# A change to a kernel

A Trainium2 kernel in Tile for eight cores. Each change is traced through the code before it is run; then its result is given, and at the end why.

## The inputs

From the reference program:

~~~python
kernel_name = 'mk_adaln_d1_jaxref_r8_395dfc'
_drawn_inputs = setup_float32
def setup_float32(seed: int=0):
    np.random.seed(seed)
    _w = jnp.asarray
    def _L0_attn_setup():
        import jax, jax.numpy as jnp
        import numpy as np
        HEADS = 16
        KV_HEADS = 4
        DIM_HEAD = 64
        SCALE = DIM_HEAD ** (-0.5)
        def _rotate_half(x):
            x1, x2 = jnp.split(x, 2, axis=-1)
            return jnp.concatenate((-x2, x1), axis=-1)
        def _rope_freqs(n, d):
            inv_freq = 1.0 / 10000.0 ** (jnp.arange(0, d, 2, dtype=jnp.float32) / d)
            freqs = jnp.einsum('i,j->ij', jnp.arange(n, dtype=jnp.float32), inv_freq)
            return jnp.concatenate((freqs, freqs), axis=-1)
        key = jax.random.key(0)
        ks = jax.random.split(key, 4)
        b, n, dim = (2, 256, 128)
        inner = HEADS * DIM_HEAD
        s = dim ** (-0.5)
        return {'x': jax.random.normal(ks[0], (b, n, dim), jnp.float32), 'Wq': jax.random.normal(ks[1], (dim, inner), jnp.float32) * s, 'Wkv': jax.random.normal(ks[2], (dim, DIM_HEAD * KV_HEADS * 2), jnp.float32) * s, 'Wo': jax.random.normal(ks[3], (inner, dim), jnp.float32) * s, 'bo': jnp.zeros((dim,), jnp.float32)}
    _L0_attn_in = _L0_attn_setup()
    def _L0_ffn_setup():
        import jax, jax.numpy as jnp
        import numpy as np
        def _binarize(w):
            alpha = jax.lax.stop_gradient(jnp.mean(jnp.abs(w), axis=1, keepdims=True))
            bw = alpha * jnp.sign(w)
            return w + jax.lax.stop_gradient(bw - w)
        key = jax.random.key(0)
        k1, k2, k3, k4, k5 = jax.random.split(key, 5)
        D, H = (128, 512)
        x = jax.random.normal(k1, (64, 196, D), dtype=jnp.float32)
        w1 = jax.random.normal(k2, (H, D), dtype=jnp.float32) * 0.02
        b1 = jax.random.normal(k3, (H,), dtype=jnp.float32) * 0.02
        w2 = jax.random.normal(k4, (D, H), dtype=jnp.float32) * 0.02
        b2 = jax.random.normal(k5, (D,), dtype=jnp.float32) * 0.02
        return {'x': x, 'w1': w1, 'b1': b1, 'w2': w2, 'b2': b2}
    _L0_ffn_in = _L0_ffn_setup()
    _L0_c = _w((lambda *s: np.random.randn(*s).astype(np.float32) * 0.05)(16, 128))
    _L0_wmod = _w((lambda *s: np.random.randn(*s).astype(np.float32) * 0.05)(128, 6 * 128) * 128 ** (-0.5))
    _d = {'L0_attn_x': _L0_attn_in['x'], 'L0_attn_Wq': _L0_attn_in['Wq'], 'L0_attn_Wkv': _L0_attn_in['Wkv'], 'L0_attn_Wo': _L0_attn_in['Wo'], 'L0_attn_bo': _L0_attn_in['bo'], 'L0_ffn_w1': _L0_ffn_in['w1'], 'L0_ffn_b1': _L0_ffn_in['b1'], 'L0_ffn_w2': _L0_ffn_in['w2'], 'L0_ffn_b2': _L0_ffn_in['b2'], 'L0_c': _L0_c, 'L0_wmod': _L0_wmod}
    _x0 = _d['L0_attn_x']
    _d['L0_attn_x'] = jax.random.normal(jax.random.fold_in(jax.random.key(0), 1), (16, 256, 128), dtype=_x0.dtype)
    del _x0
    return _d
def setup_float32(seed=0):
    import zlib
    import numpy as np
    out = dict(_drawn_inputs(seed))
    spreads = {'L0_attn_bo': (0.0, 0.325)}
    factors = {'L0_ffn_w1': 6.708, 'L0_ffn_b1': 8.0, 'L0_ffn_w2': 6.502, 'L0_ffn_b2': 8.0}
    for name, (base, spread) in spreads.items():
        noise = np.random.default_rng([zlib.crc32(name.encode()), seed]).standard_normal(out[name].shape)
        drawn = base * np.exp(spread * noise) if base else spread * noise
        out[name] = jnp.asarray(drawn.astype(out[name].dtype))
    for name, factor in factors.items():
        out[name] = (out[name] * factor).astype(out[name].dtype)
    return out
def setup_inputs():
    return {k: jnp.asarray(v).astype(jnp.bfloat16) for k, v in setup_float32(0).items()}
~~~

## The kernel

This version passes the check below.

~~~python
import numpy as np
import ml_dtypes
import concourse.bass as bass
import concourse.tile as tile
from concourse import mybir
from concourse.libnrt import (
    PhysicalAddress,
    get_dma_mask_from_physical,
    logical_to_physical_core_id,
)
AF = mybir.ActivationFunctionType
OP = mybir.AluOpType
BF = mybir.dt.bfloat16
F32 = mybir.dt.float32
AX = mybir.AxisListType
EPS = 1e-5
LO, HI = 1e-20, 1e20
ET = mybir.EngineType
ORDER = """
stat0:V mex:A msl:V mm:P fl0:P rs0:A xn0:V mcp:V gate:G dga:G cb1:G tx0:P fl2:P fl3:P ht0:V q0.1:P ra0.1:A
stat1:V rs1:A sg2:A q0.0:P r0.0:V fl1:P u0_0:P ur0_0:V u0_1:P ur0_1:V u0_23:P ur0_23:V gap:P gabc:A q1.1:P
ra1.1:A q1.0:P r1.0:V q2.1:P r2.1:V sg1:A kp0_23:P xn1:G tx1:P ht1:V q2.0:P r2.0:V kc0_23:A s2.1.1:P e2.1.1:A
q3.1:P r3.1:V rg0.1:G q3.0:P ra3.0:A rg3.0:G ab1:V al:G q4.0:P ra4.0:A rg4.0:G s2.1.0:P e2.1.0:A u1_23:P
ur1_23:V u1_01:P ur1_01:V s3.1.0:P e3.1.0:A q7.0:P r7.0:V s3.1.1:P e3.1.1:A kp1_23:P kc1_23:V s3.0.1:P
e3.0.1:A ab2:V ag:G vp0:P vc0:A s3.0.0:P e3.0.0:A q6.0:P r6.0:V s2.0.1:P e2.0.1:A vp1:P vc1:V p3.1:P rc3.1:V
rg1.1:G kp0_0:P kc0_0:A s2.0.0:P e2.0.0:A p3.0:P rc3.0:V nm3.0:V s7.0.0:P e7.0.0:A kp0_1:P kc0_1:V q5.0:P
r5.0:V s0.1.1:P e0.1.1:A q5.1:P r5.1:V s0.0.1:P e0.0.1:A p2.0:P rc2.0:V nm2.0:V s0.0.0:P e0.0.0:A w2a0:G
tw20:P cw20:V s0.1.0:P e0.1.0:A kp1_01:P kc1_01:V s1.0.0:P e1.0.0:A wog0:G q7.1:P r7.1:V s1.0.1:P e1.0.1:A
na3.1:A ng3.1:G p0.0:P rc0.0:V nm0.0:V s1.1.1:P e1.1.1:A s4.0.1:P e4.0.1:A q6.1:P r6.1:V q4.1:P r4.1:V
s1.1.0:P e1.1.0:A tw1:P s5.0.0:P e5.0.0:A p1.0:P rc1.0:V na1.0:A w2a1:G s5.0.1:P e5.0.1:A cw1:V p1.1:P rc1.1:V
na1.1:A s4.0.0:P e4.0.0:A tw21:P cw21:V p2.1:P rc2.1:V nm2.1:V s6.0.1:P e6.0.1:A p5.0:P rc5.0:V na5.0:A
t2.0+:P oc2.0+:V wog1:G s6.0.0:P e6.0.0:A p4.0:P s7.0.1:P e7.0.1:A ng1.1:G rc4.0:V nm4.0:V t2.1+:P oc2.1+:V
s7.1.0:P e7.1.0:A p6.0:P rc6.0:V nm6.0:V s5.1.0:P e5.1.0:A ng5.0:G t4.0+:P oc4.0+:V s4.1.0:P e4.1.0:A p0.1:P
s5.1.1:P e5.1.1:A ng1.0:G t0.0+:P oc0.0+:V p7.0:P rc7.0:V nm7.0:V s4.1.1:P e4.1.1:A bgd:G wb0:P wo2.0+:P
t1.1:P oc1.1:A s6.1.0:P e6.1.0:A rc0.1:V nm0.1:V p5.1:P rc5.1:V na5.1:A ng5.1:G s6.1.1:P e6.1.1:A t0.1:P
oc0.1:V p4.1:P rc4.1:V nm4.1:V s7.1.1:P e7.1.1:A tbl:A t6.0+:P oc6.0+:V wo0.0+:P st2_0:V pw0:G xc0:A p6.1:P
rc6.1:V nm6.1:V wb2:P wo6.0+:P wo4.0+:P p7.1:P rc7.1:V na7.1:A ng7.1:G t4.1+:P oc4.1+:A st2_2:V pw2:G xc2:A
wb1:P wo1.1:P wo2.1+:P wo0.1:P hb2:P h2_0:V t2_0:P fb0:P st2_1:V xc1:A pw1:G hh0:V wb3:P wo4.1+:P t6.1+:P
h2_1:G ck:V hb0:P hp0:P h2_2:V oc6.1+:V t2_2:P wo6.1+:P hh2:V t2_1:P hp2:P st2_3:V pw3:G hh1:V gl0:A f0:P
fin0:V hb1:P xc3:A h2_3:V hp1:P bp:P bs:V fb2:P fb1:P gl2:A f2:P fin2:V hb3:P LOAD t2_3:P hh3:V gl1:A f1:P
fin1:V fb3:P IF hp3:P gl3:A f3:P fin3:V
""".split()
GUARD_ENGINES = [ET.PE, ET.Activation, ET.DVE, ET.Pool, ET.SP]
WARM = 13
TAILS = 3
COMPUTE = {ET.PE, ET.Activation, ET.DVE, ET.Pool}
def input_shard_spec():
    mesh = ("core_a", "core_b", "hbm")
    return {"L0_attn_x": (mesh, None, None), "L0_c": (mesh, None)}
def _consts():
    ident = np.eye(128, dtype=np.float32)
    fold = np.zeros((128, 128), np.float32)
    for m in range(128):
        d = m if m < 64 else (m - 64 + 32) % 64
        fold[d, m] = 1.0
        fold[64 + (d + 32) % 64, m] = 1.0
    freq = 1.0 / 10000.0 ** (np.arange(0, 64, 2, dtype=np.float32) / 64)
    pos = np.array([2 * p + c for c in range(2) for p in range(128)], np.float32)
    ang = np.concatenate([freq, freq])[:, None] * pos[None, :]
    sign = np.where(np.arange(64) < 32, 1.0, -1.0)[:, None]
    table = np.concatenate([np.cos(ang), sign * np.sin(ang)], 0)
    return np.concatenate([ident, fold, table], 1).astype(ml_dtypes.bfloat16)
def kernel(tc, ins, outs):
    nc = tc.nc
    x, cin = ins["L0_attn_x"], ins["L0_c"]
    wq, wkv, wo = ins["L0_attn_Wq"], ins["L0_attn_Wkv"], ins["L0_attn_Wo"]
    w1, w2 = ins["L0_ffn_w1"], ins["L0_ffn_w2"]
    out = outs[0]
    cdram = nc.inline_tensor(_consts(), name="adaln_consts")
    with (
        tc.sbuf_pool(name="cst", bufs=1) as cst,
        tc.sbuf_pool(name="wrk", bufs=2) as wrk,
        tc.psum_pool(name="ps_s", bufs=2) as ps_s,
        tc.psum_pool(name="ps_m", bufs=3) as ps_m,
        tc.psum_pool(name="ps_o", bufs=2) as ps_o,
        tc.psum_pool(name="ps_t", bufs=1) as ps_t,
    ):
        def T(shape, dt, name):
            return cst.tile(shape, dt, name=name)
        xb = [T([128, 2, 128], BF, f"x{b}") for b in range(2)]
        con = T([128, 512], BF, "con")
        cT = T([128, 2], BF, "cT")
        wmods = T([128, 768], BF, "wmods")
        wqs = [T([128, 4, 2, 64], BF, f"wqs{g}") for g in range(4)]
        wks = T([128, 4, 2, 64], BF, "wks")
        wvs = T([128, 256], BF, "wvs")
        wos = T([128, 8, 128], BF, "wos")
        w1s = T([128, 4, 128], BF, "w1s")
        w2s = T([128, 512], BF, "w2s")
        vec = T([128, 2], BF, "vec")
        b1c = T([128, 4], BF, "b1c")
        ones = T([128, 256], BF, "ones")
        epst = T([128, 1], F32, "epst")
        mhalf = T([128, 2], F32, "mhalf")
        ident, fold, rope = con[:, 0:128], con[:, 128:256], con[:, 256:512]
        def load_wq(eng, g, d):
            eng.dma_start(out=wqs[g][:, :, d, :], in_=wq[:, g * 256:(g + 1) * 256].rearrange("k (h e) -> k h e", h=4))
        def load_wk(eng, d):
            eng.dma_start(out=wks[:, :, d, :], in_=wkv[:, 0:256].rearrange("k (h e) -> k h e", h=4))
        nc.scalar.preload_act_table_set("natural_log_exp_and_others")
        nc.sync.dma_start(out=xb[0][:], in_=x[0].rearrange("(p c) d -> p c d", c=2))
        nc.scalar.dma_start(out=cT[:], in_=cin.rearrange("b d -> d b"), allow_slow_non_contiguous=True)
        nc.sync.dma_start(out=wmods[:], in_=ins["L0_wmod"][:, :])
        nc.scalar.dma_start(out=con[:], in_=cdram[:, :])
        load_wk(nc.sync, 0)
        load_wk(nc.scalar, 1)
        load_wq(nc.sync, 0, 0)
        load_wq(nc.sync, 0, 1)
        nc.gpsimd.dma_start(out=wvs[:], in_=wkv[:, 256:512])
        nc.gpsimd.dma_start(out=xb[1][:], in_=x[1].rearrange("(p c) d -> p c d", c=2))
        nc.gpsimd.dma_start(out=w1s[:], in_=w1.rearrange("(p c) d -> p c d", c=4))
        nc.gpsimd.dma_start(out=w2s[:], in_=w2[:, :])
        for g in (1, 2, 3):
            for d in range(2):
                load_wq(nc.sync, g, d)
        nc.sync.dma_start(out=wos[:], in_=wo.rearrange("(c p) d -> p c d", p=128))
        nc.sync.dma_start(out=vec[:, 0:1], in_=ins["L0_attn_bo"].rearrange("(p o) -> p o", o=1), allow_slow_non_contiguous=True)
        nc.sync.dma_start(out=vec[:, 1:2], in_=ins["L0_ffn_b2"].rearrange("(p o) -> p o", o=1), allow_slow_non_contiguous=True)
        nc.sync.dma_start(out=b1c[:], in_=ins["L0_ffn_b1"].rearrange("(p c) -> p c", c=4))
        ex = T([128, 2], F32, "ex")
        sc = T([128, 2], BF, "sc")
        mod = T([128, 6, 2], F32, "mod")
        ca1 = T([128, 2], F32, "ca1")
        cb1 = T([128, 2], F32, "cb1")
        xn = [T([128, 2, 128], BF, f"xn{b}") for b in range(2)]
        hT = [T([128, 256], BF, f"hT{b}") for b in range(2)]
        gcl = T([128, 2, 2], F32, "gcl")
        gt = T([128, 2, 2], F32, "gt")
        bgt = T([128, 2, 2], F32, "bgt")
        dg = T([128, 2, 3, 128], BF, "dg")
        gabc = T([128, 2, 128], BF, "gabc")
        wog = [T([128, 8, 128], BF, f"wog{b}") for b in range(2)]
        al = T([128, 5], F32, "al")
        ag = T([128, 2], F32, "ag")
        junk = T([128, 512], BF, "junk")
        sg1 = T([128, 4, 128], BF, "sg1")
        sg2 = T([128, 512], BF, "sg2")
        w1T = T([128, 512], BF, "w1T")
        w2T = [T([128, 4, 128], BF, f"w2T{b}") for b in range(2)]
        lg = [T([128, 2], F32, f"lg{b}") for b in range(2)]
        w2a = [T([128, 512], BF, f"w2a{b}") for b in range(2)]
        cl = T([128, 64], F32, "cl")
        bad = T([128, 64], BF, "bad")
        bs = T([1, 1], F32, "bs")
        flag = T([1, 1], mybir.dt.int32, "flag")
        kk = T([128, 8, 256], BF, "kk")
        va = T([128, 8, 2, 65], BF, "va")
        qs = T([128, 8, 2, 4, 128], BF, "qs")
        ob = T([128, 8, 2, 256], BF, "ob")
        oT = T([128, 8, 2, 2, 128], BF, "oT")
        rcs = T([128, 8, 2, 4], F32, "rcs")
        mv = [T([128, 2, 2], F32, f"mv{b}") for b in range(2)]
        st = [T([128, 2, 6], F32, f"st{b}") for b in range(2)]
        rs = [T([128, 2], F32, f"rs{b}") for b in range(2)]
        mvt = [T([128, 2], F32, f"mvt{j}") for j in range(4)]
        stt = [T([128, 6], F32, f"stt{j}") for j in range(4)]
        rst = [T([128, 1], F32, f"rst{j}") for j in range(4)]
        vet = [T([128, 1], F32, f"vet{j}") for j in range(4)]
        x1 = [T([128, 128], F32, f"x1{j}") for j in range(4)]
        h2 = [T([128, 128], BF, f"h2{j}") for j in range(4)]
        h2T = [T([128, 128], BF, f"h2T{j}") for j in range(4)]
        hg = [T([128, 4, 128], BF, f"hg{j}") for j in range(4)]
        land = T([128, 8, 512], BF, "land")
        fin = land[:, 0, :]
        ps = {}
        pTs = {}
        left = [4] * 4
        def copy(e, out, in_):
            if e == "A":
                nc.scalar.copy(out=out, in_=in_)
            else:
                nc.vector.tensor_copy(out=out, in_=in_)
        def op_stat(e, b):
            for c in range(2):
                nc.vector.bn_stats(out=st[b][:, c, :], in_=xb[b][:, c, :])
            for c in range(2):
                nc.vector.bn_aggr(out=mv[b][:, c, :], in_=st[b][:, c, :])
        def op_rs(e, b):
            nc.scalar.activation(out=lg[b][:], in_=mv[b][:, :, 1], func=AF.Ln, bias=epst[:, 0:1])
            nc.scalar.activation(out=rs[b][:], in_=lg[b][:], func=AF.Exp, scale=-0.5)
        def op_xn(e, b):
            eng = nc.gpsimd if e == "G" else nc.vector
            for c in range(2):
                eng.tensor_scalar(out=xn[b][:, c, :], in0=xb[b][:, c, :], scalar1=mv[b][:, c, 0:1], scalar2=rs[b][:, c:c + 1], op0=OP.subtract, op1=OP.mult)
        def op_tx(e, b):
            tp = ps["tx", b] = ps_t.tile([128, 256], BF, name="tp", tag="t")
            for c in range(2):
                nc.tensor.transpose(out=tp[:, c * 128:(c + 1) * 128], in_=xn[b][:, c, :], identity=ident)
        def op_ht(e, b):
            nc.vector.tensor_scalar(out=hT[b][:], in0=ps.pop(("tx", b))[:], scalar1=ca1[:, b:b + 1], scalar2=mod[:, 0, b:b + 1], op0=OP.mult, op1=OP.add)
        def op_mex(e):
            nc.scalar.activation(out=ex[:], in_=cT[:], func=AF.Exp, scale=-1.0)
        def op_msl(e):
            nc.vector.tensor_scalar_add(out=ex[:], in0=ex[:], scalar1=1.0)
            nc.vector.reciprocal(out=ex[:], in_=ex[:])
            nc.vector.tensor_mul(out=sc[:], in0=ex[:], in1=cT[:])
        def op_mm(e):
            mps = ps["mm"] = ps_t.tile([128, 6, 2], F32, name="mps", tag="t")
            for j in range(6):
                nc.tensor.matmul(out=mps[:, j, :], lhsT=wmods[:, j * 128:(j + 1) * 128], rhs=sc[:], start=True, stop=True)
        def op_mcp(e):
            mps = ps.pop("mm")
            nc.vector.tensor_scalar_add(out=ca1[:], in0=mps[:, 1, :], scalar1=1.0)
            nc.vector.tensor_copy(out=mod[:], in_=mps[:])
        def op_u(e, b, g0, n):
            u = ps["u", b, g0] = ps_m.tile([128, n, 256], F32, name="u", tag="m")
            for k in range(n):
                nc.tensor.matmul(out=u[:, k, :], lhsT=wks[:, g0 + k].rearrange("p d e -> p (d e)"), rhs=hT[b][:], start=True, stop=True)
        def op_ur(e, b, g0, n):
            ur = ps["ur", b, g0] = wrk.tile([128, n, 256], BF, name="ur", tag="ur", bufs=5)
            nc.vector.tensor_mul(out=ur[:], in0=ps.pop(("u", b, g0))[:], in1=rope.unsqueeze(1).to_broadcast([128, n, 256]))
        def op_kp(e, b, g0, n):
            kp = ps["kp", b, g0] = ps_m.tile([128, n, 256], F32, name="kp", tag="m")
            nc.tensor.matmul(out=kp[:], lhsT=fold, rhs=ps.pop(("ur", b, g0))[:], start=True, stop=True)
        def op_kc(e, b, g0, n):
            copy(e, kk[:, 4 * b + g0:4 * b + g0 + n, :], ps.pop(("kp", b, g0))[:])
        def op_vp(e, b):
            vp = ps["vp", b] = ps_m.tile([128, 2, 256], F32, name="vp", tag="m")
            for kc in range(2):
                nc.tensor.matmul(out=vp[:, kc, :], lhsT=hT[b][:, kc * 128:(kc + 1) * 128], rhs=wvs[:], start=True, stop=True)
        def op_vc(e, b):
            copy(e, va[:, 4 * b:4 * b + 4, :, 0:64], ps.pop(("vp", b))[:].rearrange("p k (g d) -> p g k d", g=4))
        def rope4(qc):
            return rope[:, qc * 128:(qc + 1) * 128].unsqueeze(1).to_broadcast([128, 4, 128])
        def op_q(e, bg, qc):
            b, g = divmod(bg, 4)
            qp = ps["q", bg, qc] = ps_m.tile([128, 4, 128], F32, name="qp", tag="m")
            for h in range(4):
                nc.tensor.matmul(out=qp[:, h, :], lhsT=wqs[g][:, h].rearrange("p d e -> p (d e)"), rhs=hT[b][:, qc * 128:(qc + 1) * 128], start=True, stop=True)
        def op_r(e, bg, qc):
            nc.vector.tensor_mul(out=qs[:, bg, qc], in0=ps.pop(("q", bg, qc))[:], in1=rope4(qc))
        def op_ra(e, bg, qc):
            qa = ps["qa", bg, qc] = wrk.tile([128, 4, 128], BF, name="qa", tag="qa", bufs=4)
            nc.scalar.copy(out=qa[:], in_=ps.pop(("q", bg, qc))[:])
        def op_rg(e, bg, qc):
            nc.gpsimd.tensor_mul(out=qs[:, bg, qc], in0=ps.pop(("qa", bg, qc))[:], in1=rope4(qc))
        def op_s(e, bg, qc, kc):
            if (bg, qc) not in pTs:
                pTs[bg, qc] = wrk.tile([128, 2, 4, 128], BF, name="pT", tag="pT", bufs=16)
            sp = ps["s", bg, qc, kc] = ps_s.tile([128, 512], F32, name="sp", tag="s")
            nc.tensor.matmul(out=sp[:], lhsT=kk[:, bg, kc * 128:(kc + 1) * 128], rhs=qs[:, bg, qc].rearrange("p h q -> p (h q)"), start=True, stop=True)
        def op_e(e, bg, qc, kc):
            nc.scalar.activation(out=pTs[bg, qc][:, kc].rearrange("p h q -> p (h q)"), in_=ps.pop(("s", bg, qc, kc))[:], func=AF.Exp, scale=0.125)
        def op_p(e, bg, qc):
            pT = pTs.pop((bg, qc))
            op = ps["p", bg, qc] = ps_o.tile([128, 4, 65], F32, name="op", tag="o")
            for h in range(4):
                for kc in range(2):
                    nc.tensor.matmul(out=op[:, h, :], lhsT=pT[:, kc, h, :], rhs=va[:, bg, kc, :], start=kc == 0, stop=kc == 1)
        def op_rc(e, bg, qc):
            nc.vector.reciprocal(out=rcs[:, bg, qc], in_=ps["p", bg, qc][:, :, 64])
        def op_nm(e, bg, qc):
            nc.vector.tensor_mul(
                out=ob[:, bg, qc].rearrange("p (h d) -> p h d", h=4),
                in0=ps.pop(("p", bg, qc))[:, :, 0:64], in1=rcs[:, bg, qc].unsqueeze(2).to_broadcast([128, 4, 64]))
        def op_na(e, bg, qc):
            oa = ps["oa", bg, qc] = wrk.tile([128, 4, 64], BF, name="oa", tag="oa", bufs=4)
            nc.scalar.copy(out=oa[:], in_=ps["p", bg, qc][:, :, 0:64])
        def op_ng(e, bg, qc):
            nc.gpsimd.tensor_mul(
                out=ob[:, bg, qc].rearrange("p (h d) -> p h d", h=4),
                in0=ps.pop(("oa", bg, qc))[:], in1=rcs[:, bg, qc].unsqueeze(2).to_broadcast([128, 4, 64]))
        def op_fl(e, n=1):
            warm = ps_o.tile([128, 256], F32, name="warm", tag="o")
            for _ in range(n):
                nc.tensor.matmul(out=warm[:], lhsT=ones[:, 0:128], rhs=ones[:], start=True, stop=True)
        def op_t(e, bg, n, qc):
            tp = ps["t", bg, qc] = ps_t.tile([128, n, 2, 128], BF, name="tp", tag="t")
            for k in range(n):
                for j in range(2):
                    nc.tensor.transpose(out=tp[:, k, j, :], in_=ob[:, bg + k, qc, j * 128:(j + 1) * 128], identity=ident)
        def op_oc(e, bg, n, qc):
            copy(e, oT[:, bg:bg + n, qc], ps.pop(("t", bg, qc))[:])
        def op_wb(e, ch):
            b, qc = divmod(ch, 2)
            wp = ps["w", ch] = ps_m.tile([128, 128], F32, name="wp", tag="m")
            nc.tensor.matmul(out=wp[:], lhsT=ones[:, 0:128], rhs=dg[:, b, 1, :], start=True, stop=False)
            nc.tensor.matmul(out=wp[:], lhsT=ident, rhs=xb[b][:, qc, :], start=False, stop=False)
        def op_wo(e, bg, n, qc):
            for k in range(bg, bg + n):
                b, g = divmod(k, 4)
                left[2 * b + qc] -= 1
                for j in range(2):
                    nc.tensor.matmul(out=ps["w", 2 * b + qc][:], lhsT=oT[:, k, qc, j, :], rhs=wog[b][:, 2 * g + j, :], start=False, stop=j == 1 and left[2 * b + qc] == 0)
        def op_st2(e, ch):
            nc.vector.bn_stats(out=stt[ch][:], in_=ps["w", ch][:])
            nc.vector.bn_aggr(out=mvt[ch][:], in_=stt[ch][:])
            nc.vector.tensor_scalar_add(out=vet[ch][:], in0=mvt[ch][:, 1:2], scalar1=EPS)
        def op_xc(e, ch):
            copy(e, x1[ch][:], ps["w", ch][:])
        def op_pw(e, ch):
            nc.gpsimd.tensor_tensor(out=rst[ch][:], in0=vet[ch][:], in1=mhalf[:, 0:1], op=OP.pow)
        def op_h2(e, ch):
            eng = nc.gpsimd if e == "G" else nc.vector
            eng.tensor_scalar(out=h2[ch][:], in0=x1[ch][:], scalar1=mvt[ch][:, 0:1], scalar2=rst[ch][:, 0:1], op0=OP.subtract, op1=OP.mult)
        def op_t2(e, ch):
            tp = ps["t2", ch] = ps_t.tile([128, 128], BF, name="tp2", tag="t")
            nc.tensor.transpose(out=tp[:], in_=h2[ch][:], identity=ident)
        def op_hh(e, ch):
            b = ch // 2
            nc.vector.tensor_scalar(out=h2T[ch][:], in0=ps.pop(("t2", ch))[:], scalar1=cb1[:, b:b + 1], scalar2=mod[:, 3, b:b + 1], op0=OP.mult, op1=OP.add)
        def op_tbl(e):
            pass
        def op_hb(e, ch):
            pool, tag = (ps_s, "s") if e == "P" else (ps_m, "m")
            hp = ps["hp", ch] = pool.tile([128, 4, 128], F32, name="hp", tag=tag)
            nc.tensor.matmul(out=hp[:], lhsT=ident, rhs=b1c[:].unsqueeze(2).to_broadcast([128, 4, 128]), start=True, stop=False)
        def op_hp(e, ch):
            for k in range(4):
                nc.tensor.matmul(out=ps["hp", ch][:, k, :], lhsT=w1T[:, k * 128:(k + 1) * 128], rhs=h2T[ch][:], start=False, stop=k == 3)
        def op_gl(e, ch):
            nc.scalar.activation(out=hg[ch][:], in_=ps.pop(("hp", ch))[:], func=AF.Gelu)
        def op_fb(e, ch):
            pool, tag = (ps_o, "o") if e == "P" else (ps_m, "m")
            fp = ps["f", ch] = pool.tile([128, 128], F32, name="fp", tag=tag)
            nc.tensor.matmul(out=fp[:], lhsT=ones[:, 0:128], rhs=dg[:, ch // 2, 2, :], start=True, stop=False)
        def op_f(e, ch):
            for k in range(4):
                nc.tensor.matmul(out=ps["f", ch][:], lhsT=hg[ch][:, k, :], rhs=w2T[ch // 2][:, k, :], start=False, stop=k == 3)
        def op_fin(e, ch):
            nc.vector.tensor_add(out=fin[:, ch * 128:(ch + 1) * 128], in0=ps.pop(("f", ch))[:], in1=x1[ch][:])
        def op_ck(e):
            r = rcs[:].rearrange("p s q h -> p (s q h)")
            nc.vector.tensor_scalar(out=cl[:], in0=r, scalar1=LO, scalar2=HI, op0=OP.max, op1=OP.min)
            nc.vector.tensor_tensor(out=bad[:], in0=cl[:], in1=r, op=OP.not_equal)
        def op_bp(e):
            bp = ps["bp"] = ps_t.tile([128, 64], F32, name="bp", tag="t")
            nc.tensor.matmul(out=bp[:], lhsT=ones[:, 0:128], rhs=bad[:], start=True, stop=True)
        def op_bs(e):
            nc.vector.tensor_reduce(out=bs[:], in_=ps.pop("bp")[0:1, :], axis=AX.X, op=OP.add)
            nc.vector.tensor_copy(out=flag[:], in_=bs[:])
        def op_cb1(e):
            nc.gpsimd.tensor_scalar_add(out=cb1[:], in0=mod[:, 4, :], scalar1=1.0)
        def op_gate(e):
            for i, j in ((0, 2), (1, 5)):
                nc.gpsimd.tensor_scalar(out=gt[:, i, :], in0=mod[:, j, :], scalar1=0.0, scalar2=2.0, op0=OP.is_ge, op1=OP.mult)
            nc.gpsimd.tensor_scalar_add(out=gt[:], in0=gt[:], scalar1=-1.0)
            for i, j in ((0, 2), (1, 5)):
                nc.gpsimd.tensor_mul(out=gcl[:, i, :], in0=gt[:, i, :], in1=mod[:, j, :])
            nc.gpsimd.tensor_scalar_max(out=gcl[:], in0=gcl[:], scalar1=0.25)
            nc.gpsimd.tensor_mul(out=gcl[:], in0=gcl[:], in1=gt[:])
        def diag(j, b, col):
            nc.gpsimd.tensor_scalar(out=dg[:, b, j, :], in0=ident, scalar1=col, scalar2=0.0, op0=OP.mult, op1=OP.add)
        def op_dga(e):
            for b in range(2):
                diag(0, b, gcl[:, 0, b:b + 1])
        def op_gap(e):
            gap = ps["gap"] = ps_t.tile([128, 2, 128], F32, name="gap", tag="t")
            nc.tensor.matmul(out=gap[:], lhsT=ones[:, 0:128], rhs=dg[:, :, 0, :], start=True, stop=True)
        def op_gabc(e):
            copy(e, gabc[:], ps.pop("gap")[:])
        def op_wog(e, b):
            nc.gpsimd.tensor_mul(out=wog[b][:], in0=wos[:], in1=gabc[:, b, :].unsqueeze(1).to_broadcast([128, 8, 128]))
        def op_bgd(e):
            for i in range(2):
                nc.gpsimd.tensor_scalar(out=bgt[:, i, :], in0=gcl[:, i, :], scalar1=vec[:, i:i + 1], scalar2=None, op0=OP.mult)
            for b in range(2):
                diag(1, b, bgt[:, 0, b:b + 1])
                diag(2, b, bgt[:, 1, b:b + 1])
        def op_ab1(e):
            if e == "A":
                for c in range(4):
                    nc.scalar.activation(out=junk[:, c * 128:(c + 1) * 128], in_=w1s[:, c, :], func=AF.Abs, accum_out=al[:, c:c + 1])
            else:
                nc.vector.tensor_reduce(out=al[:, 0:4], in_=w1s[:], axis=AX.X, op=OP.add, apply_absolute_value=True)
        def op_ab2(e):
            if e == "A":
                nc.scalar.activation(out=junk[:], in_=w2s[:], func=AF.Abs, accum_out=al[:, 4:5])
            else:
                nc.vector.tensor_reduce(out=al[:, 4:5], in_=w2s[:], axis=AX.X, op=OP.add, apply_absolute_value=True)
        def op_sg1(e):
            nc.scalar.sign(out=sg1[:], in_=w1s[:])
        def op_sg2(e):
            nc.scalar.sign(out=sg2[:], in_=w2s[:])
        def op_al(e):
            for c in range(4):
                nc.gpsimd.tensor_scalar(out=sg1[:, c, :], in0=sg1[:, c, :], scalar1=al[:, c:c + 1], scalar2=1.0 / 128, op0=OP.mult, op1=OP.mult)
        def op_ag(e):
            nc.gpsimd.tensor_scalar(out=ag[:], in0=gcl[:, 1, :], scalar1=al[:, 4:5], scalar2=1.0 / 512, op0=OP.mult, op1=OP.mult)
        def op_w2a(e, b):
            nc.gpsimd.tensor_scalar(out=w2a[b][:], in0=sg2[:], scalar1=ag[:, b:b + 1], scalar2=0.0, op0=OP.mult, op1=OP.add)
        def op_tw1(e):
            tw = ps["tw1"] = ps_t.tile([128, 512], BF, name="tw", tag="t")
            for c in range(4):
                nc.tensor.transpose(out=tw[:, c * 128:(c + 1) * 128], in_=sg1[:, c, :], identity=ident)
        def op_cw1(e):
            copy(e, w1T[:], ps.pop("tw1")[:])
        def op_tw2(e, b):
            tw = ps["tw2", b] = ps_t.tile([128, 512], BF, name="tw", tag="t")
            for c in range(4):
                nc.tensor.transpose(out=tw[:, c * 128:(c + 1) * 128], in_=w2a[b][:].rearrange("d (p c) -> d c p", c=4)[:, c, :], identity=ident)
        def op_cw2(e, b):
            copy(e, w2T[b][:].rearrange("p c d -> p (c d)"), ps.pop(("tw2", b))[:])
        table = {}
        for b in range(2):
            for n, f in (("stat", op_stat), ("rs", op_rs), ("xn", op_xn), ("tx", op_tx), ("ht", op_ht), ("vp", op_vp), ("vc", op_vc),
                         ("wog", op_wog), ("w2a", op_w2a), ("tw2", op_tw2), ("cw2", op_cw2)):
                table[f"{n}{b}"] = (f, b)
            for g in ("0", "1", "01", "23", "2", "3"):
                for n, f in (("u", op_u), ("ur", op_ur), ("kp", op_kp), ("kc", op_kc)):
                    table[f"{n}{b}_{g}"] = (f, b, int(g[0]), len(g))
        for ch in range(4):
            for n, f in (("wb", op_wb), ("st2_", op_st2), ("xc", op_xc), ("pw", op_pw), ("h2_", op_h2), ("t2_", op_t2), ("hh", op_hh),
                         ("hb", op_hb), ("hp", op_hp), ("gl", op_gl), ("fb", op_fb), ("f", op_f), ("fin", op_fin)):
                table[f"{n}{ch}"] = (f, ch)
        for bg in range(8):
            for qc in range(2):
                u = f"{bg}.{qc}"
                for n, f in (("q", op_q), ("r", op_r), ("p", op_p), ("rc", op_rc), ("nm", op_nm), ("ra", op_ra), ("rg", op_rg), ("na", op_na), ("ng", op_ng)):
                    table[n + u] = (f, bg, qc)
                for kc in range(2):
                    table[f"s{u}.{kc}"] = (op_s, bg, qc, kc)
                    table[f"e{u}.{kc}"] = (op_e, bg, qc, kc)
                for n, f in (("t", op_t), ("oc", op_oc), ("wo", op_wo)):
                    table[n + u] = (f, bg, 1, qc)
                    table[n + u + "+"] = (f, bg, 2, qc)
        for k in range(8):
            table[f"fl{k}"] = (op_fl,)
        for n, f in (("mex", op_mex), ("msl", op_msl), ("mm", op_mm), ("mcp", op_mcp), ("tbl", op_tbl), ("ck", op_ck), ("bp", op_bp), ("bs", op_bs),
                     ("cb1", op_cb1), ("gate", op_gate), ("dga", op_dga), ("gap", op_gap), ("gabc", op_gabc), ("bgd", op_bgd), ("ab1", op_ab1), ("ab2", op_ab2),
                     ("sg1", op_sg1), ("sg2", op_sg2), ("al", op_al), ("ag", op_ag), ("tw1", op_tw1), ("cw1", op_cw1)):
            table[n] = (f,)
        def run(name, e):
            f, *args = table[name]
            f(e, *args)
        with tc.manual_schedule(engines=COMPUTE):
            nc.vector.memset(ones[:], 1.0)
            nc.vector.memset(epst[:], EPS)
            nc.gpsimd.memset(mhalf[:], -0.5)
            for b in range(2):
                nc.gpsimd.memset(va[:, 4 * b:4 * b + 4, :, 64:65], 1.0)
            op_fl("P", WARM)
            cut = ORDER.index("IF")
            for item in ORDER[:cut]:
                if item == "LOAD":
                    vals = nc.values_load(flag[0:1, 0:1], engines=GUARD_ENGINES, min_val=0, max_val=8192)
                else:
                    run(*item.split(":"))
        def exact_group(bg):
            one = bass.ds(bg, 1)
            for qc in range(2):
                for hp in range(2):
                    sx = ps_m.tile([128, 2, 256], F32, name="sx", tag="m")
                    for h in range(2):
                        nc.tensor.matmul(out=sx[:, h, :], lhsT=qs[:, one, qc, 2 * hp + h, :].rearrange("p o q -> p (o q)"), rhs=kk[:, one, :].rearrange("p o k -> p (o k)"), start=True, stop=True)
                    mx = wrk.tile([128, 2], F32, name="mx", tag="mx")
                    nc.vector.tensor_reduce(out=mx[:], in_=sx[:], axis=AX.X, op=OP.max)
                    nc.vector.tensor_scalar_mul(out=mx[:], in0=mx[:], scalar1=-0.125)
                    pq = wrk.tile([128, 2, 256], BF, name="pq", tag="pq")
                    for h in range(2):
                        nc.scalar.activation(out=pq[:, h, :], in_=sx[:, h, :], func=AF.Exp, scale=0.125, bias=mx[:, h:h + 1])
                    tp = ps_t.tile([128, 2, 2, 128], BF, name="tx", tag="t")
                    for h in range(2):
                        for kc in range(2):
                            nc.tensor.transpose(out=tp[:, h, kc, :], in_=pq[:, h, kc * 128:(kc + 1) * 128], identity=ident)
                    pt = wrk.tile([128, 2, 2, 128], BF, name="pt", tag="pt")
                    nc.vector.tensor_copy(out=pt[:], in_=tp[:])
                    ox = ps_m.tile([128, 2, 65], F32, name="ox", tag="m")
                    for h in range(2):
                        for kc in range(2):
                            nc.tensor.matmul(out=ox[:, h, :], lhsT=pt[:, h, kc, :], rhs=va[:, one, kc, :].rearrange("p o d -> p (o d)"), start=kc == 0, stop=kc == 1)
                    rx = wrk.tile([128, 2], F32, name="rx", tag="rx")
                    nc.vector.reciprocal(out=rx[:], in_=ox[:, :, 64])
                    nc.vector.tensor_mul(
                        out=ob[:, one, qc, hp * 128:(hp + 1) * 128].rearrange("p o (h d) -> p (o h) d", h=2),
                        in0=ox[:, :, 0:64], in1=rx[:].unsqueeze(2).to_broadcast([128, 2, 64]))
                tt = ps_t.tile([128, 2, 128], BF, name="tt", tag="t")
                for j in range(2):
                    nc.tensor.transpose(out=tt[:, j, :], in_=ob[:, one, qc, j * 128:(j + 1) * 128].rearrange("p o q -> p (o q)"), identity=ident)
                nc.vector.tensor_copy(out=oT[:, one, qc].rearrange("p o j q -> p (o j) q"), in_=tt[:])
        with tc.If(vals > 0):
            with tc.For_i(0, 8, 1) as bg:
                exact_group(bg)
            for ch in range(4):
                b, qc = divmod(ch, 2)
                left[ch] = 4
                op_wb("P", ch)
                op_wo("P", 4 * b, 4, qc)
                op_st2("V", ch)
                op_xc("V", ch)
                op_pw("G", ch)
                op_h2("V", ch)
                op_t2("P", ch)
                op_hh("V", ch)
            for ch in range(TAILS):
                op_hb("X", ch)
                op_hp("P", ch)
                op_gl("A", ch)
                op_fb("X", ch)
                op_f("P", ch)
                op_fin("V", ch)
        with tc.manual_schedule(engines=COMPUTE):
            for item in ORDER[cut + 1:]:
                run(*item.split(":"))
        with tc.collective(replica_groups=[list(range(8))], shared_outs=[land[:, 1:8, :]], sems=2) as cc:
            recv = cc.sems
            for arm in tc.SwitchCoreId([ET.Pool, ET.SP], n=128):
                r = arm.logical % 8
                base = arm.logical - r
                src = int(arm) % 128
                dst = logical_to_physical_core_id(base, arm.node_id_4)
                if r == 0:
                    tot = 0
                    for q in range(1, 8):
                        s = logical_to_physical_core_id(base + q, arm.node_id_4)
                        tot += bin(get_dma_mask_from_physical(s, dst)).count("1")
                    cc.wait_entry_barrier(synchronizes=[land[:, 1:8, :]])
                    pairs = out.rearrange("(r b) (p c) d -> b p r (c d)", b=2, c=2)
                    nc.sync.dma_start(out=pairs[0][:, 0, :], in_=land[:, 0, 0:256])
                    cc.wait_inc(recv[0], tot, acquire=[land[:, 1:8, 0:256]])
                    nc.sync.dma_start(out=pairs[0][:, 1:8, :], in_=land[:, 1:8, 0:256])
                    cc.wait_inc(recv[1], 2 * tot, acquire=[land[:, 1:8, 256:512]])
                    nc.sync.dma_start(out=pairs[1], in_=land[:, :, 256:512])
                else:
                    pa = PhysicalAddress.from_phys(dst, node_id=arm.node_id_4)
                    mask = get_dma_mask_from_physical(src, dst)
                    for lo, hi, sem in ((0, 256, recv[0]), (256, 384, recv[1]), (384, 512, recv[1])):
                        cc.remote_dma(land[:, r, lo:hi], fin[:, lo:hi], remote_sem=sem, pid=pa.pnc, routing_id=pa.rid, dma_engine_mask=mask)
~~~

## The check

Each version is built for the chip and then run in the instruction-level simulator with its race detector on. The run must end, and the outputs must be finite and agree with the reference within bounds. A version can fail by a data race, a semaphore race, a deadlock, NaN or inf, wrong values, a read of memory that it has not written, or a refusal by the build. The simulator fills memory that was never written with NaN and refuses most reads of bytes that still belong to an earlier tile. Tile gives a tile its slot at its first write; tiles of one tag take their slots in the order in which the code first writes them, while other ready work may be reordered; a deadlock over slots is found when the kernel is built. The race detector takes semaphore waits and drains, with what follows from them, as order. Queue order serves between TensorE's matmuls and transposes, except in the row-tile case below; on another engine it does not order a compute instruction's write after an earlier compute instruction's read, whatever the distance. It also counts as data races, when nothing orders them, two engines on one PSUM bank and 32-partition quadrant, reads included; two matmuls from different row tiles of one tiling mode into one bank and quadrant; and two Pool instructions in which different Q7 cores both read or both write the same 16 partitions, the cores being counted from each operand's start partition. A wait on an engine's compute instruction covers its earlier compute instructions. Most reads of SBUF or PSUM bytes last written under another tensor's name are refused, padding included.

## Change 1, to the kernel above

~~~diff
--- before.py
+++ after.py
@@ -17,28 +17,7 @@
 LO, HI = 1e-20, 1e20
 ET = mybir.EngineType
 ORDER = """
-stat0:V mex:A msl:V mm:P fl0:P rs0:A xn0:V mcp:V gate:G dga:G cb1:G tx0:P fl2:P fl3:P ht0:V q0.1:P ra0.1:A
-stat1:V rs1:A sg2:A q0.0:P r0.0:V fl1:P u0_0:P ur0_0:V u0_1:P ur0_1:V u0_23:P ur0_23:V gap:P gabc:A q1.1:P
-ra1.1:A q1.0:P r1.0:V q2.1:P r2.1:V sg1:A kp0_23:P xn1:G tx1:P ht1:V q2.0:P r2.0:V kc0_23:A s2.1.1:P e2.1.1:A
-q3.1:P r3.1:V rg0.1:G q3.0:P ra3.0:A rg3.0:G ab1:V al:G q4.0:P ra4.0:A rg4.0:G s2.1.0:P e2.1.0:A u1_23:P
-ur1_23:V u1_01:P ur1_01:V s3.1.0:P e3.1.0:A q7.0:P r7.0:V s3.1.1:P e3.1.1:A kp1_23:P kc1_23:V s3.0.1:P
-e3.0.1:A ab2:V ag:G vp0:P vc0:A s3.0.0:P e3.0.0:A q6.0:P r6.0:V s2.0.1:P e2.0.1:A vp1:P vc1:V p3.1:P rc3.1:V
-rg1.1:G kp0_0:P kc0_0:A s2.0.0:P e2.0.0:A p3.0:P rc3.0:V nm3.0:V s7.0.0:P e7.0.0:A kp0_1:P kc0_1:V q5.0:P
-r5.0:V s0.1.1:P e0.1.1:A q5.1:P r5.1:V s0.0.1:P e0.0.1:A p2.0:P rc2.0:V nm2.0:V s0.0.0:P e0.0.0:A w2a0:G
-tw20:P cw20:V s0.1.0:P e0.1.0:A kp1_01:P kc1_01:V s1.0.0:P e1.0.0:A wog0:G q7.1:P r7.1:V s1.0.1:P e1.0.1:A
-na3.1:A ng3.1:G p0.0:P rc0.0:V nm0.0:V s1.1.1:P e1.1.1:A s4.0.1:P e4.0.1:A q6.1:P r6.1:V q4.1:P r4.1:V
-s1.1.0:P e1.1.0:A tw1:P s5.0.0:P e5.0.0:A p1.0:P rc1.0:V na1.0:A w2a1:G s5.0.1:P e5.0.1:A cw1:V p1.1:P rc1.1:V
-na1.1:A s4.0.0:P e4.0.0:A tw21:P cw21:V p2.1:P rc2.1:V nm2.1:V s6.0.1:P e6.0.1:A p5.0:P rc5.0:V na5.0:A
-t2.0+:P oc2.0+:V wog1:G s6.0.0:P e6.0.0:A p4.0:P s7.0.1:P e7.0.1:A ng1.1:G rc4.0:V nm4.0:V t2.1+:P oc2.1+:V
-s7.1.0:P e7.1.0:A p6.0:P rc6.0:V nm6.0:V s5.1.0:P e5.1.0:A ng5.0:G t4.0+:P oc4.0+:V s4.1.0:P e4.1.0:A p0.1:P
-s5.1.1:P e5.1.1:A ng1.0:G t0.0+:P oc0.0+:V p7.0:P rc7.0:V nm7.0:V s4.1.1:P e4.1.1:A bgd:G wb0:P wo2.0+:P
-t1.1:P oc1.1:A s6.1.0:P e6.1.0:A rc0.1:V nm0.1:V p5.1:P rc5.1:V na5.1:A ng5.1:G s6.1.1:P e6.1.1:A t0.1:P
-oc0.1:V p4.1:P rc4.1:V nm4.1:V s7.1.1:P e7.1.1:A tbl:A t6.0+:P oc6.0+:V wo0.0+:P st2_0:V pw0:G xc0:A p6.1:P
-rc6.1:V nm6.1:V wb2:P wo6.0+:P wo4.0+:P p7.1:P rc7.1:V na7.1:A ng7.1:G t4.1+:P oc4.1+:A st2_2:V pw2:G xc2:A
-wb1:P wo1.1:P wo2.1+:P wo0.1:P hb2:P h2_0:V t2_0:P fb0:P st2_1:V xc1:A pw1:G hh0:V wb3:P wo4.1+:P t6.1+:P
-h2_1:G ck:V hb0:P hp0:P h2_2:V oc6.1+:V t2_2:P wo6.1+:P hh2:V t2_1:P hp2:P st2_3:V pw3:G hh1:V gl0:A f0:P
-fin0:V hb1:P xc3:A h2_3:V hp1:P bp:P bs:V fb2:P fb1:P gl2:A f2:P fin2:V hb3:P LOAD t2_3:P hh3:V gl1:A f1:P
-fin1:V fb3:P IF hp3:P gl3:A f3:P fin3:V
+stat0:V mex:A msl:V mm:P fl0:P rs0:A xn0:V mcp:V gate:G dga:G cb1:G tx0:P fl2:P fl3:P ht0:V q0.1:P ra0.1:A stat1:V rs1:A sg2:A q0.0:P r0.0:V fl1:P u0_0:P ur0_0:V u0_1:P ur0_1:V u0_23:P ur0_23:V gap:P gabc:A q1.1:P ra1.1:A q1.0:P r1.0:V q2.1:P r2.1:V sg1:A kp0_23:P xn1:G tx1:P ht1:V q2.0:P r2.0:V kc0_23:A s2.1.1:P e2.1.1:A q3.1:P r3.1:V rg0.1:G q3.0:P ra3.0:A rg3.0:G ab1:V al:G q4.0:P ra4.0:A rg4.0:G s2.1.0:P e2.1.0:A u1_23:P ur1_23:V u1_01:P ur1_01:V s3.1.0:P e3.1.0:A q7.0:P r7.0:V s3.1.1:P e3.1.1:A kp1_23:P kc1_23:V s3.0.1:P e3.0.1:A ab2:V ag:G vp0:P vc0:A s3.0.0:P e3.0.0:A q6.0:P r6.0:V s2.0.1:P e2.0.1:A vp1:P vc1:V p3.1:P rc3.1:V rg1.1:G kp0_0:P kc0_0:A s2.0.0:P e2.0.0:A p3.0:P rc3.0:V nm3.0:V s7.0.0:P e7.0.0:A kp0_1:P kc0_1:V q5.0:P r5.0:V s0.1.1:P e0.1.1:A q5.1:P r5.1:V s0.0.1:P e0.0.1:A p2.0:P rc2.0:V nm2.0:V s0.0.0:P e0.0.0:A w2a0:G tw20:P cw20:V s0.1.0:P e0.1.0:A kp1_01:P kc1_01:V s1.0.0:P e1.0.0:A wog0:G q7.1:P r7.1:V s1.0.1:P e1.0.1:A na3.1:A ng3.1:G p0.0:P rc0.0:V nm0.0:V s1.1.1:P e1.1.1:A s4.0.1:P e4.0.1:A q6.1:P r6.1:V q4.1:P r4.1:V s1.1.0:P e1.1.0:A tw1:P s5.0.0:P e5.0.0:A p1.0:P rc1.0:V na1.0:A w2a1:G s5.0.1:P e5.0.1:A cw1:V p1.1:P rc1.1:V na1.1:A s4.0.0:P e4.0.0:A tw21:P cw21:V p2.1:P rc2.1:V nm2.1:V s6.0.1:P e6.0.1:A p5.0:P rc5.0:V na5.0:A t2.0+:P oc2.0+:V wog1:G s6.0.0:P e6.0.0:A p4.0:P s7.0.1:P e7.0.1:A ng1.1:G rc4.0:V nm4.0:V t2.1+:P oc2.1+:V s7.1.0:P e7.1.0:A p6.0:P rc6.0:V nm6.0:V s5.1.0:P e5.1.0:A ng5.0:G t4.0+:P oc4.0+:V s4.1.0:P e4.1.0:A p0.1:P s5.1.1:P e5.1.1:A ng1.0:G t0.0+:P oc0.0+:V p7.0:P rc7.0:V nm7.0:V s4.1.1:P e4.1.1:A bgd:G wb0:P wo2.0+:P t1.1:P oc1.1:A s6.1.0:P e6.1.0:A rc0.1:V nm0.1:V p5.1:P rc5.1:V na5.1:A ng5.1:G s6.1.1:P e6.1.1:A t0.1:P oc0.1:V p4.1:P rc4.1:V nm4.1:V s7.1.1:P e7.1.1:A tbl:A t6.0+:P oc6.0+:V wo0.0+:P st2_0:V pw0:G xc0:A p6.1:P rc6.1:V nm6.1:V wb2:P wo6.0+:P wo4.0+:P p7.1:P rc7.1:V na7.1:A ng7.1:G t4.1+:P oc4.1+:A st2_2:V pw2:G xc2:A wb1:P wo1.1:P wo2.1+:P wo0.1:P hb2:P h2_0:V t2_0:P fb0:P st2_1:V xc1:A pw1:G hh0:V wb3:P wo4.1+:P t6.1+:P h2_1:G ck:V hb0:P hp0:P h2_2:V oc6.1+:V bp:P bs:V t2_2:P wo6.1+:P hh2:V t2_1:P hp2:P st2_3:V pw3:G hh1:V gl0:A f0:P fin0:V hb1:P xc3:A h2_3:V hp1:P fb2:P fb1:P gl2:A f2:P fin2:V hb3:P t2_3:P hh3:V gl1:A f1:P LOAD fin1:V fb3:P IF hp3:P gl3:A f3:P fin3:V
 """.split()
 GUARD_ENGINES = [ET.PE, ET.Activation, ET.DVE, ET.Pool, ET.SP]
 WARM = 13
~~~

### Trace

1. The diff by hunk, in order. There is one hunk, inside the `ORDER` string.
   a. The many-line string becomes one line. `.split()` splits on any whitespace.
   b. `bp:P bs:V` moves from after `hp1:P` to after `oc6.1+:V`. This touches pool `ps_t` tag "t" (bufs=1), `bad`, `bs` and `flag`.
   c. `LOAD` moves from between `hb3:P` and `t2_3:P` to between `f1:P` and `fin1:V`. This touches the reads of `flag[0:1, 0:1]` by PE, Activation, DVE, Pool and SP.
   No shape, tile, semaphore or function body changes.

2. Is anything lost or doubled in the reflow? The early part agrees item by item at the old line breaks: `ra0.1:A stat1:V`, `q1.1:P ra1.1:A`, `e2.1.1:A q3.1:P`, `u1_23:P ur1_23:V`, `s3.0.1:P e3.0.1:A`, `rc3.1:V rg1.1:G`, `q5.0:P r5.0:V`, `w2a0:G tw20:P`, `na1.1:A s4.0.0:P`, `p0.1:P s5.1.1:P`, `t0.1:P oc0.1:V`, `p6.1:P rc6.1:V`, `xc2:A wb1:P`, `t6.1+:P h2_1:G`. The tail has one `bp`, one `bs`, one `LOAD` and one `IF`. `ORDER.index("IF")` still cuts before `hp3:P gl3:A f3:P fin3:V`. Only b and c remain.

3. Is `bad` complete at the earlier `bp`? The writer is `op_ck`: `nc.vector.tensor_tensor(out=bad[:], in0=cl[:], in1=r, op=OP.not_equal)`. The new tail is `h2_1:G ck:V hb0:P hp0:P h2_2:V oc6.1+:V bp:P bs:V t2_2:P`. `ck` still comes before `bp`, with a dependency from DVE to PE through `rhs=bad[:]`. `ck` reads all 8*2*4 = 64 columns of `rcs`. The late writers `rc0.1`, `rc5.1`, `rc4.1`, `rc6.1` and `rc7.1` all stand ahead of it, and `ck` itself has not moved. No column is read unwritten.

4. Slots of tag "t", which has a single slot. The old sequence at the tail was t2_0 → hh0, t6.1+ → oc6.1+, t2_2 → hh2, t2_1 → hh1, bp → bs, t2_3 → hh3. The new one is t2_0 → hh0, t6.1+ → oc6.1+, bp → bs, t2_2 → hh2, t2_1 → hh1, t2_3 → hh3. In each pair the reader is written before the next tile's first write: `oc6.1+:V` before `bp:P`, `bs:V` before `t2_2:P`, `hh2:V` before `t2_1:P`, `hh1:V` before `t2_3:P`. A sequence in which the next writer stood ahead of the previous reader on a fixed queue would deadlock; none does.

5. Could the fixed queues still form a cycle around the new place? PE runs `wo4.1+ t6.1+ hb0 hp0 bp t2_2 wo6.1+ t2_1 hp2`. DVE runs `hh0 ck h2_2 oc6.1+ bs hh2 st2_3 hh1`.
   - PE `hp0` needs `hh0`, earlier on DVE. `hb0` needs a tag "s" slot; at most `hb2` holds one, and the exp reads `e6.1.1` and `e7.1.1` are far ahead on Activation.
   - DVE `h2_2` needs `x1[2]` from `xc2:A`, and `rst[2]` from `pw2:G`. Pool has `pw2`, `pw1`, `h2_1` ahead; `h2_1` needs `xc1:A` and `pw1`, which need `wo0.1`, `wo1.1` and `wo2.1+`, all earlier on PE than `bp`.
   - DVE `oc6.1+` needs `t6.1+`, earlier on PE than `bp`.
   - PE `bp` waits for `oc6.1+` and `ck`; DVE `bs` waits for `bp`; PE `t2_2` waits for `bs` and `h2_2`.
   Every edge points to something earlier in the one written list, so there is no cycle.

6. Does the move change the contents of an open PSUM group? Between `wb3` and the closing `wo6.1+` the "w",3 group is open in a tag "m" bank. `bp` is `start=True` into the `ps_t` bank, a different pool tile. The Trainium skill's PSUM page says that a first matmul clears has_written bits in only the bank of its output, on the quadrants it writes. The "w" bank keeps its bits, and so do the two "hp" banks opened by `hb0` and `hb2`. The transposes after it (`t2_2`) do not accumulate. The sums are unharmed.

7. Bank conflict: `bp` writes all 128 partitions of the slot that `oc6.1+` read on DVE. Slot reuse makes `bp` wait for that reader. `bs` reads `ps.pop("bp")[0:1, :]` on DVE, after `bp` by data dependency, and `t2_2` rewrites the bank only after that read releases the slot. The later reader `hh2` is tied to `t2_2`. Two engines never meet there unordered. The name change from "tp" to "bp" to "tp2" is also harmless: `bp` writes 64 fp32 columns and reads only those, and `t2_2` writes the 128 bf16 columns that `hh2` reads.

8. Is `flag` valid at the new `LOAD`? `op_bs` writes `bs`, then `nc.vector.tensor_copy(out=flag[:], in_=bs[:])`. That now stands earlier, and `LOAD` later, so the distance grows. All five engines read one 4-byte word, which has one writer. Nothing writes `flag` after it: `op_bs` is not called in the guarded body. The reads find 0 to 64*128 = 8192, matching `max_val=8192`.

9. `LOAD` neighbours. On PE it now follows `f1` and precedes `fb3`; on Activation it follows `gl1`; on DVE it sits between `hh3` and `fin1`; on Pool it follows `pw3`. SP is outside `COMPUTE`, but its read still depends on `flag`. Can the load block something that `flag` needs? `flag` needs `bs`, well ahead on DVE, which needs `bp` on PE, ahead of PE's load. No cycle arises. `vals` is still assigned before the cut, so `tc.If(vals > 0)` has its value.

10. What lies between `LOAD` and `IF`: `fin1:V fb3:P`. `fin1` reads "f",1, finished by `f1` ahead of it. `fb3` takes an `ps_o` slot: users in order are fb0, fb2, fb1, fb3, released by fin0, fin2, fin1; `fin0` and `fin2` stand ahead of `fb3`. This order is the same as in the old text.

11. Does the guarded body see other state? The dictionary at the cut holds ("hp",3) from `hb3` in tag "s" and ("f",3) from `fb3` in tag "o", as previously. `t2_3` and `hh3` are done before the cut in both versions. The body recomputes `h2T[3]` and the three tails into `ps_m`, and `hp3` after it uses whichever `h2T[3]` is current. `left[3]` is zero at the cut, and the body resets it with `left[ch] = 4`.
   The tag "t" slot is free at the cut because `hh3` read the last tile.

12. The sink: `fin0`, `fin2`, `fin1` and `fin3` all still run before the collective reads `fin`. The values computed on the normal path are unchanged, since only a check sum and a register load moved.

13. Weighing. The riskiest new access is `bp`'s write of the single "t" slot between `oc6.1+` and `t2_2`; it closes on `oc6.1+:V bp:P bs:V t2_2:P`, where each reader precedes the next writer. The later `LOAD` closes on `tensor_copy(out=flag[:], in_=bs[:])` standing far ahead. No fault was found, and the forecast is a pass.

Verdict before the run: it passes the check (chance of passing: 95 in 100).

### Result

The version passed the check.

## Why change 1 passed

A near version deadlocked:

~~~text
concourse.bass_interp.DeadlockException: Deadlock detected!
Tile tp2_922 (needed by I-923, InstMatmult from kernel.py::277) is waiting for a slot of tag 't' of pool 'ps_t' (bufs=1); all of that tag's slots are held by bp_918.
If the tiles on a line above must be live at the same time, raise bufs= for their tag or give some of them another tag.
Core 0, ins I-924, InstMatmult from kernel.py::263 deadlocked waiting for instruction I-923, InstMatmult from kernel.py::277 to start in instruction I-924
Core 0, ins I-925, InstMatmult from kernel.py::263 deadlocked waiting for instruction I-924, InstMatmult from kernel.py::263 to start in instruction I-925
[cut]
~~~

From that version to this one:

~~~diff
--- before.py
+++ after.py
@@ -18,5 +18,5 @@
 ET = mybir.EngineType
 ORDER = """
-stat0:V mex:A msl:V mm:P fl0:P rs0:A xn0:V mcp:V gate:G dga:G cb1:G tx0:P fl2:P fl3:P ht0:V q0.1:P ra0.1:A stat1:V rs1:A sg2:A q0.0:P r0.0:V fl1:P u0_0:P ur0_0:V u0_1:P ur0_1:V u0_23:P ur0_23:V gap:P gabc:A q1.1:P ra1.1:A q1.0:P r1.0:V q2.1:P r2.1:V sg1:A kp0_23:P xn1:G tx1:P ht1:V q2.0:P r2.0:V kc0_23:A s2.1.1:P e2.1.1:A q3.1:P r3.1:V rg0.1:G q3.0:P ra3.0:A rg3.0:G ab1:V al:G q4.0:P ra4.0:A rg4.0:G s2.1.0:P e2.1.0:A u1_23:P ur1_23:V u1_01:P ur1_01:V s3.1.0:P e3.1.0:A q7.0:P r7.0:V s3.1.1:P e3.1.1:A kp1_23:P kc1_23:V s3.0.1:P e3.0.1:A ab2:V ag:G vp0:P vc0:A s3.0.0:P e3.0.0:A q6.0:P r6.0:V s2.0.1:P e2.0.1:A vp1:P vc1:V p3.1:P rc3.1:V rg1.1:G kp0_0:P kc0_0:A s2.0.0:P e2.0.0:A p3.0:P rc3.0:V nm3.0:V s7.0.0:P e7.0.0:A kp0_1:P kc0_1:V q5.0:P r5.0:V s0.1.1:P e0.1.1:A q5.1:P r5.1:V s0.0.1:P e0.0.1:A p2.0:P rc2.0:V nm2.0:V s0.0.0:P e0.0.0:A w2a0:G tw20:P cw20:V s0.1.0:P e0.1.0:A kp1_01:P kc1_01:V s1.0.0:P e1.0.0:A wog0:G q7.1:P r7.1:V s1.0.1:P e1.0.1:A na3.1:A ng3.1:G p0.0:P rc0.0:V nm0.0:V s1.1.1:P e1.1.1:A s4.0.1:P e4.0.1:A q6.1:P r6.1:V q4.1:P r4.1:V s1.1.0:P e1.1.0:A tw1:P s5.0.0:P e5.0.0:A p1.0:P rc1.0:V na1.0:A w2a1:G s5.0.1:P e5.0.1:A cw1:V p1.1:P rc1.1:V na1.1:A s4.0.0:P e4.0.0:A tw21:P cw21:V p2.1:P rc2.1:V nm2.1:V s6.0.1:P e6.0.1:A p5.0:P rc5.0:V na5.0:A t2.0+:P oc2.0+:V wog1:G s6.0.0:P e6.0.0:A p4.0:P s7.0.1:P e7.0.1:A ng1.1:G rc4.0:V nm4.0:V t2.1+:P oc2.1+:V s7.1.0:P e7.1.0:A p6.0:P rc6.0:V nm6.0:V s5.1.0:P e5.1.0:A ng5.0:G t4.0+:P oc4.0+:V s4.1.0:P e4.1.0:A p0.1:P s5.1.1:P e5.1.1:A ng1.0:G t0.0+:P oc0.0+:V p7.0:P rc7.0:V nm7.0:V s4.1.1:P e4.1.1:A bgd:G wb0:P wo2.0+:P t1.1:P oc1.1:A s6.1.0:P e6.1.0:A rc0.1:V nm0.1:V p5.1:P rc5.1:V na5.1:A ng5.1:G s6.1.1:P e6.1.1:A t0.1:P oc0.1:V p4.1:P rc4.1:V nm4.1:V s7.1.1:P e7.1.1:A tbl:A t6.0+:P oc6.0+:V wo0.0+:P st2_0:V pw0:G xc0:A p6.1:P rc6.1:V nm6.1:V wb2:P wo6.0+:P wo4.0+:P p7.1:P rc7.1:V na7.1:A ng7.1:G t4.1+:P oc4.1+:A st2_2:V pw2:G xc2:A wb1:P wo1.1:P wo2.1+:P wo0.1:P hb2:P h2_0:V t2_0:P fb0:P st2_1:V xc1:A pw1:G hh0:V wb3:P wo4.1+:P t6.1+:P h2_1:G ck:V hb0:P hp0:P bp:P h2_2:V oc6.1+:V t2_2:P wo6.1+:P hh2:V bs:V t2_1:P hp2:P st2_3:V pw3:G hh1:V gl0:A f0:P fin0:V hb1:P xc3:A h2_3:V hp1:P fb2:P fb1:P gl2:A f2:P fin2:V hb3:P t2_3:P hh3:V gl1:A f1:P LOAD fin1:V fb3:P IF hp3:P gl3:A f3:P fin3:V
+stat0:V mex:A msl:V mm:P fl0:P rs0:A xn0:V mcp:V gate:G dga:G cb1:G tx0:P fl2:P fl3:P ht0:V q0.1:P ra0.1:A stat1:V rs1:A sg2:A q0.0:P r0.0:V fl1:P u0_0:P ur0_0:V u0_1:P ur0_1:V u0_23:P ur0_23:V gap:P gabc:A q1.1:P ra1.1:A q1.0:P r1.0:V q2.1:P r2.1:V sg1:A kp0_23:P xn1:G tx1:P ht1:V q2.0:P r2.0:V kc0_23:A s2.1.1:P e2.1.1:A q3.1:P r3.1:V rg0.1:G q3.0:P ra3.0:A rg3.0:G ab1:V al:G q4.0:P ra4.0:A rg4.0:G s2.1.0:P e2.1.0:A u1_23:P ur1_23:V u1_01:P ur1_01:V s3.1.0:P e3.1.0:A q7.0:P r7.0:V s3.1.1:P e3.1.1:A kp1_23:P kc1_23:V s3.0.1:P e3.0.1:A ab2:V ag:G vp0:P vc0:A s3.0.0:P e3.0.0:A q6.0:P r6.0:V s2.0.1:P e2.0.1:A vp1:P vc1:V p3.1:P rc3.1:V rg1.1:G kp0_0:P kc0_0:A s2.0.0:P e2.0.0:A p3.0:P rc3.0:V nm3.0:V s7.0.0:P e7.0.0:A kp0_1:P kc0_1:V q5.0:P r5.0:V s0.1.1:P e0.1.1:A q5.1:P r5.1:V s0.0.1:P e0.0.1:A p2.0:P rc2.0:V nm2.0:V s0.0.0:P e0.0.0:A w2a0:G tw20:P cw20:V s0.1.0:P e0.1.0:A kp1_01:P kc1_01:V s1.0.0:P e1.0.0:A wog0:G q7.1:P r7.1:V s1.0.1:P e1.0.1:A na3.1:A ng3.1:G p0.0:P rc0.0:V nm0.0:V s1.1.1:P e1.1.1:A s4.0.1:P e4.0.1:A q6.1:P r6.1:V q4.1:P r4.1:V s1.1.0:P e1.1.0:A tw1:P s5.0.0:P e5.0.0:A p1.0:P rc1.0:V na1.0:A w2a1:G s5.0.1:P e5.0.1:A cw1:V p1.1:P rc1.1:V na1.1:A s4.0.0:P e4.0.0:A tw21:P cw21:V p2.1:P rc2.1:V nm2.1:V s6.0.1:P e6.0.1:A p5.0:P rc5.0:V na5.0:A t2.0+:P oc2.0+:V wog1:G s6.0.0:P e6.0.0:A p4.0:P s7.0.1:P e7.0.1:A ng1.1:G rc4.0:V nm4.0:V t2.1+:P oc2.1+:V s7.1.0:P e7.1.0:A p6.0:P rc6.0:V nm6.0:V s5.1.0:P e5.1.0:A ng5.0:G t4.0+:P oc4.0+:V s4.1.0:P e4.1.0:A p0.1:P s5.1.1:P e5.1.1:A ng1.0:G t0.0+:P oc0.0+:V p7.0:P rc7.0:V nm7.0:V s4.1.1:P e4.1.1:A bgd:G wb0:P wo2.0+:P t1.1:P oc1.1:A s6.1.0:P e6.1.0:A rc0.1:V nm0.1:V p5.1:P rc5.1:V na5.1:A ng5.1:G s6.1.1:P e6.1.1:A t0.1:P oc0.1:V p4.1:P rc4.1:V nm4.1:V s7.1.1:P e7.1.1:A tbl:A t6.0+:P oc6.0+:V wo0.0+:P st2_0:V pw0:G xc0:A p6.1:P rc6.1:V nm6.1:V wb2:P wo6.0+:P wo4.0+:P p7.1:P rc7.1:V na7.1:A ng7.1:G t4.1+:P oc4.1+:A st2_2:V pw2:G xc2:A wb1:P wo1.1:P wo2.1+:P wo0.1:P hb2:P h2_0:V t2_0:P fb0:P st2_1:V xc1:A pw1:G hh0:V wb3:P wo4.1+:P t6.1+:P h2_1:G ck:V hb0:P hp0:P h2_2:V oc6.1+:V bp:P bs:V t2_2:P wo6.1+:P hh2:V t2_1:P hp2:P st2_3:V pw3:G hh1:V gl0:A f0:P fin0:V hb1:P xc3:A h2_3:V hp1:P fb2:P fb1:P gl2:A f2:P fin2:V hb3:P t2_3:P hh3:V gl1:A f1:P LOAD fin1:V fb3:P IF hp3:P gl3:A f3:P fin3:V
 """.split()
 GUARD_ENGINES = [ET.PE, ET.Activation, ET.DVE, ET.Pool, ET.SP]
~~~

The easiest place to break was the single slot of tag "t" (`ps_t`, bufs=1). In the passing order, `oc6.1+:V bp:P bs:V t2_2:P` puts each tile's reader ahead of the next tile's first write. PE's `bp` waits for DVE's `oc6.1+`, and `t2_2` waits for `bs`. On DVE, `bs` stands before `hh2`, and the DVE work that `bp` needs first, `ck` and `oc6.1+`, stands ahead of `bs`.

The near version wrote `bp:P h2_2:V oc6.1+:V t2_2:P wo6.1+:P hh2:V bs:V`. There `t2_2` needs the slot that `bp` holds. `bp`'s only reader, `bs`, is queued on DVE behind `hh2`, and `hh2` reads the output of `t2_2`. That is a cycle: `t2_2` → `bs` → `hh2` → `t2_2`. The message names the slot half: `tp2_922` (needed by I-923) waits for tag 't', "all of that tag's slots are held by bp_918". The `hh2` half follows from `ORDER` under `manual_schedule`; the uncut lines do not name it. The later matmuls I-924 and I-925 are only blocked behind I-923.

The deciding rule is slot reuse in a bufs=1 tag combined with fixed engine order; it comes from the code and the message. The later `LOAD` is safe because `flag` has one writer, in `op_bs`, well ahead of it.

On a chip. No chip run of this version is shown, and a pass in the simulator leaves that open.

The trace in hindsight. The forecast was right. Step 4 decided it: it listed the tag "t" tiles old and new and required each reader before the next first write, which is the condition that the near version breaks with `t2_2` ahead of `bs`; the cycle also needs `bs` to stand behind `hh2` on DVE, which step 4 does not spell out. Step 5 added the DVE and PE queues and found no back edge. Recounted: 64 columns of `rcs`, 64*128 = 8192, four decrements of `left[3]`, two slots of tag "o"; all hold. One detail is false: step 2 counts `na1.1:A s4.0.0:P` among the old line breaks, but the old text broke before `na1.1:A`, between `rc1.1:V` and `na1.1:A`. The items agree there too, so its conclusion stands. The pass settles, for the simulator, the doubts on the slot order and on the later `LOAD`; the guarded body of steps 8 and 11 is closed by the code alone, since no output here shows that the branch was taken.

To carry over. When an entry of a hand-written `ORDER` that fills a bufs=1 PSUM tag is moved, list that tag's tiles in the new order and check that each one's last reader precedes the next one's first writer, and that this reader is not queued behind an instruction needing that next tile.
